# A change to a kernel

A Trainium2 kernel in raw Bass. Each change is traced through the code before it is run; then its result is given, and at the end why.

## The kernel

This version passes the check below. Parts that the changes do not touch are left out, as marked.

~~~python
from contextlib import ExitStack
import concourse.bass as bass
from concourse import mybir
F32 = mybir.dt.float32
F32R = mybir.dt.float32r
F16 = mybir.dt.float16
I32 = mybir.dt.int32
U32 = mybir.dt.uint32
ALU = mybir.AluOpType
ACT = mybir.ActivationFunctionType
AX = mybir.AxisListType
P = 128
# ... lines 13 to 16 left out
def sem_chain(eng, sem, base, per=0, it=0, between=None):
    count = [base]
    def step(ins):
        if ins is None:
            return count[0]
        count[0] += 1
        ins.then_inc(sem, 1)
        if between:
            between()
        eng.wait_ge(sem, it * per + count[0])
        return count[0]
    return step
def build_block(nc, x, Wq, Wk, Wkg1, Wkg2, bkg2, Wv, Wg, bg, Wo, ln1_w, ln2_w, W1, W3, W2,
                router_w, expert_bias, gate_proj, up_proj, down_proj, out):
    B, L, D = x.shape
    T = B * L
    NT = T // P
    TPB = L // P
    KC = D // P
    E, _, I = gate_proj.shape
    F = W1.shape[1]
    QK = Wq.shape[1]
    R = Wkg1.shape[1]
    H = 16
    KD = QK // H
    HD = D // H
    DH = HD // KC
    KS = float(HD) ** -0.5
    NORMALIZER = 16.0
# ... lines 46 to 51 stand in the diff
    IC = 2
    assert QK == P and D == 2 * P and B * H * KD * HD == 4 * P * HD and L == 512
    QC, KCOL, ZC, VC, GC = 0, QK, 2 * QK, 3 * QK, 3 * QK + D
    WA = 3 * QK + 2 * D
    FT = [(c * P, min(P, F - c * P)) for c in range((F + P - 1) // P)]
    NF = len(FT)
    FULL = F // P * P
    REST = F - FULL
    assert 2 * REST == P
    HP = [slice(0, P)] * (NF - 1) + [slice(REST, P)]
    xr = x.rearrange("b l d -> (b l) d").rearrange("(t p) d -> p t d", p=P)
    outr = out.rearrange("b l d -> (b l) d").rearrange("(t p) d -> p t d", p=P)
    v_dram = nc.dram_tensor("v_scratch", (B, HD, H, L), F32, kind="Internal").ap()
    rows_dram = nc.dram_tensor("rows_scratch", (SLOTS, ROW), F32, kind="Internal").ap()
    y_dram = [nc.dram_tensor(f"y_scratch{i}", (T + P, D), F32, kind="Internal").ap() for i in range(2)]
    with ExitStack() as ctx:
        def sem(name):
            return ctx.enter_context(nc.semaphore(name))
        def sb(name, shape, dt, scope=ctx):
            return scope.enter_context(nc.sbuf_tensor(name, shape, dt))
        xn = sb("xn", [P, NT, D], F32)
        ident = sb("ident", [P, P], F32)
        ident16 = sb("ident16", [P, P], F16)
        slot_u = sb("slot_u", [P, TOP, NT], U32)
        tile_expert = sb("tile_expert", [1, SLOT_TILES], U32)
        ones16 = sb("ones16", [P, P], F16)
        before16 = sb("before16", [P, P], F16)
        sumk = sb("sumk", [P, 2 * P - H], F32)
        head_i = sb("head_i", [P, H], I32)
# ... lines 81 to 86 stand in the diff
        ln2 = sb("ln2", [P, KC], F32)
        bz = sb("bz", [P, 1], F32)
        bgT = sb("bgT", [P, KC], F32)
        eb = sb("eb", [P, E], F32)
        bst = sb("bst", [P, NT, 6], F32)
        mv = sb("mv", [P, NT, 2], F32)
        bz_neg = sb("bz_neg", [P, 1], F32)
# ... lines 94 to 98 left out
        lg = sb("lg", [P, NT, E], F32)
        w13_raw = sb("w13_raw", [P, KC, 2 * F], F32)
        att = ExitStack()
        q_sb = sb("q_sb", [P, T], F32, att)
        k_sb = sb("k_sb", [P, T], F32, att)
        a_sb = sb("a_sb", [P, T], F32, att)
        vrep = sb("vrep", [P, 2, 2, L], F32, att)
        kv = sb("kv", [P, 2, 2, L], F32, att)
        st = sb("st", [P, 2, 2, L], F32, att)
        qs = sb("qs", [P, 2, 2, L], F32, att)
        zrow_f = sb("zrow", [P, 2 * P + 32], F32, att)
        zrow = zrow_f[:, 0:ROW]
        sb("fill1", [P, KC * 2 * I - 2 * P - 32], F32, att)
        g_sb = sb("g_sb", [P, KC, T], F32, att)
        wo = sb("wo", [P, KC, D], F32, att)
        w13 = sb("w13", [P, 2, KC, 2 * F], F16, att)
        w2 = sb("w2", [P, NF, D], F32, att)
        pre = ExitStack()
        w_a = sb("w_a", [P, 2, KC, WA], F16, pre)
        rw = sb("rw", [P, 2, KC, E], F16, pre)
        pre1 = ExitStack()
        wa_raw = sb("wa_raw", [P, KC, WA], F32, pre1)
        wk2 = sb("wk2", [R, QK], F32, pre1)
# ... lines 122 to 127 left out
        def rsb(name, shape=(P, NT, E), dt=F32):
            return sb(name, list(shape), dt, rt)
        mx = rsb("mx", (P, NT))
        m8 = rsb("m8", (P, NT, 8))
        gt = rsb("gt")
        eq = rsb("eq")
        need = rsb("need", (P, NT))
        eqc = rsb("eqc")
        Msel = rsb("Msel")
        M16 = rsb("M16", dt=F16)
        ex = rsb("ex")
        sm = rsb("sm", (P, NT))
        wgt = rsb("wgt")
        tot = rsb("tot", (P, E, NT))
        inc = rsb("inc", (P, E, NT))
        over = rsb("over", (P, E, NT))
        ntl = rsb("ntl", (P, E))
        ntc = rsb("ntc", (P, E))
        base = rsb("base", (P, E))
        slot = rsb("slot")
        cnt = rsb("cnt")
# ... lines 149 to 154 stand in the diff
        sg = sb("sg", [P, 2, L], F32, att)
        h_mlp = sb("h_mlp", [P, NF, L], F32, att)
        sb("fill_rt", [P, 640], F32, att)
        rows = sb("rows", [P, NT, ROW], F32, att)
        oT = sb("oT", [P, KC, L], F32, att)
        pre2 = ExitStack()
# ... lines 161 to 165 left out
        sq = sb("sq", [P, TPB, D], F32, att)
        gs = sb("gs", [P, KC, L], F32, att)
# ... lines 168 to 171 left out
        on = sb("on", [P, TPB, D], F32, att)
        an2 = sb("an2", [P, TPB, D], F32, att)
        ghead = [sb(f"ghead{i}", [P, TPB * H], F32, att) for i in range(3)]
        grow = [sb(f"grow{i}", [P, TPB], F32, att) for i in range(4)]
        att.close()
        UN = 16
        w_gu_f = sb("w_gu", [P, E + 1, KC * 2 * I], F32)
        w_gu = w_gu_f[:, :, :].bitcast(F16).rearrange("p e (a c n) -> p e a c n", a=2, c=KC)
        gu_raw = w_gu_f[:, :, :].rearrange("p e (c n) -> p e c n", c=KC)
        X = sb("X", [P, UN, ROW], F32)
        sb("fill2", [P, KC * T + KC * D - UN * ROW], F32)
        xT = sb("xT", [P, 2, 2, KC, P], F16)
        y = sb("y", [P, UN, D], F32)
        sl = sb("sl", [P, 2, I], F32)
        h = sb("h", [P, 2, I], F32)
# ... lines 187 to 192 left out
        sum_ps = ctx.enter_context(nc.psum_tensor("sum_ps", [P, 2, 512], F32))
        PS = T0, T1 = [turn_ps[:, i, :] for i in range(2)]
        M = [mm_ps[:, i, :] for i in range(4)]
        O0, O1 = [sum_ps[:, i, :] for i in range(2)]
        K_BANK, A_BANK = M[3], O1
        NBANK = 3
# ... lines 199 to 206 stand in the diff
            row_dve row_rstd an2_ready tpn_ready an2hi_ready an2lo_ready gu_ready sg_ready hf_ready w2_ready xc_ready y_zero ew_ready ewh_ready wd_in xt_ready xh_ready xe_ready eg_ready sl_ready
            hm_ready ht_ready he_ready dn_ready ye_ready y_out0 y_out1 y_slots act_turn3 xr_in ysum_ready
            silu_ready tile_chain tiles_named fin_mul out_ready out_done""".split()}
        y_out = [s["y_out0"], s["y_out1"]]
        x_in = [sem(f"row_in{i}") for i in range(UN)]
        raw_in = [sem(f"raw_in{i}") for i in range(E // 2)]
        vr_in = [s["vr_in0"], s["vr_in1"]]
        vt_out = [s["vt_out0"], s["vt_out1"]]
        def rsqrt_seed(step, r, v, magic=RSQRT_MAGIC):
            step(nc.vector.tensor_scalar(r.bitcast(I32), v.bitcast(I32), 1, None, ALU.logical_shift_right))
            nc_i = nc.vector.tensor_scalar(r.bitcast(I32), r.bitcast(I32), -1.0, float(magic), ALU.mult, ALU.add)
            return nc_i
        def rsqrt_newton_neg(step, r, neg_half_v, t):
            for n in range(NEWTON):
                step(nc.vector.tensor_tensor(t, r, r, ALU.mult))
                step(nc.vector.tensor_tensor(t, t, neg_half_v, ALU.mult))
                ins = nc.vector.scalar_tensor_tensor(out=r, in0=t, scalar=1.5, in1=r, op0=ALU.add, op1=ALU.mult)
# ... lines 224 to 226 left out
        xq = [s[f"x_in{c}"] for c in range(B)]
# ... lines 228 to 246 left out
        def outs_at(u):
            return [(1 + m // OUTS, m % OUTS) for m in range(STEP_ENDS[u - 1] if u else 0, STEP_ENDS[u])]
        def turned_before(p, i):
            return p + 1 if i == G0_OUT and p < B - 1 else None
        def triple(pe, out_ap, pairs):
            for n, (lhsT, rhs) in enumerate(pairs):
# ... lines 253 to 258 stand in the diff
        QUARTER = P // 4
        PER = QUARTER // H
        def value_dim(u, j):
            n = 2 * u + j
            return n // DH * DH + n % 4 * PER + n % DH // 4
        def wait(eng, sem_, value):
            if not isinstance(value, int) or value > 0:
                eng.wait_ge(sem_, value)
        def turns(eng, step_fn):
            batch = lambda i: i if 0 <= i < B else None
            for it in range(1, B + 2):
                for u in range(U):
                    step_fn(batch(it), batch(it - 1), batch(it - 2), u)
        head4 = lambda ap: ap.rearrange("p (t h) -> p t h", t=TPB)
        def attention_over(eng):
            eng.wait_ge(s["xc_ready"], 2 * B + 2)
        GROUPS = SLOT_TILES // UN
        def expert(eng, t):
            return eng.value_load(tile_expert[0:1, bass.ds(t, 1)], min_val=0, max_val=E - 1)
# ... lines 278 to 282 left out
        def experts_at(c, u):
            if not isinstance(c, int):
                return ()
            e = (c - B + 2) * U + u - 1
# ... lines 287 to 289 left out
        def _(sp):
            def load_x(c):
                sp.dma_start(xn[:, c * TPB:(c + 1) * TPB, :], xr[:, c * TPB:(c + 1) * TPB, :]).then_inc(xq[c], 16)
            load_x(0)
            for w, col in ((Wv, VC), (Wg, GC)):
                sp.dma_start(wa_raw[:, :, col:col + D], w.rearrange("(c p) n -> p c n", p=P)).then_inc(s["wa_in"], 16)
            for w, col in ((Wq, QC), (Wk, KCOL)):
                sp.dma_start(wa_raw[:, :, col:col + QK], w.rearrange("(c p) n -> p c n", p=P)).then_inc(s["wa_in"], 16)
            for c in range(1, B):
                load_x(c)
            for i, w in enumerate((W1, W3)):
                w_rows = w.rearrange("(c p) n -> p c n", p=P)
                sp.dma_start(w13_raw[:, :, i * FULL:(i + 1) * FULL], w_rows[:, :, 0:FULL]).then_inc(s["w13_in"], 16)
                sp.dma_start(w13_raw[:, :, 2 * FULL + i * REST:2 * FULL + (i + 1) * REST],
                             w_rows[:, :, FULL:F]).then_inc(s["w13_in"], 16)
            for c in range(KC):
                sp.dma_start(wo[:, c, :], bass.AP(tensor=Wo.tensor, offset=Wo.offset + c * DH * D,
                                                      ap=[[D, DH], [HD * D, H], [1, D]])).then_inc(s["wo_in"], 16)
            nfull = F // P
            sp.dma_start(w2[:, 0:nfull, :], W2[0:nfull * P].rearrange("(c p) n -> p c n", p=P)).then_inc(s["w2_in"], 16)
            sp.dma_start(w2[HP[-1], nfull, :], W2[nfull * P:F]).then_inc(s["w2_in"], 16)
            sp.sem_inc(vt_out[0], 16)
            sp.sem_inc(vt_out[1], 16)
            def store_values(b, c):
                sp.wait_ge(s["vt_ready"], b * 2 + (c + 1))
                sp.dma_start(v_dram[bass.ds(b, 1), c * DH:(c + 1) * DH].rearrange("b d h l -> (b d h) l"),
                             vt[:, c, :]).then_inc(vt_out[c], 16)
            def load_values(b, u):
                if u == 0:
                    for c in range(2):
                        sp.wait_ge(vt_out[c], 16 * (b + 2))
                if b > 0 or u >= 2:
                    sp.wait_ge(s["kv_ready"], b * U + (u + 1))
                for j in range(2):
                    src = v_dram[bass.ds(b, 1), value_dim(u, j)].rearrange("b h l -> (b h) l")
                    sp.dma_start(vrep[:, u % 2, j, :], bass.AP(tensor=src.tensor, offset=src.offset,
# ... lines 326 to 329 left out
                load_values(0, u)
            for u in range(U):
                load_values((u + 2) // U, (u + 2) % U)
                for p, i in outs_at(u):
                    if i in (V0_OUT, V1_OUT):
                        store_values(p, i - V0_OUT)
            for b in range(1, B):
# ... lines 337 to 343 stand in the diff
                    sp.dma_start(gu_raw[:, e + 1, :, i * I:(i + 1) * I],
                                 w[e].rearrange("(c p) n -> p c n", p=P)).then_inc(raw_in[e // 2], 16)
            for e in range(E):
                load_gate_up(e)
            def load_down(e0, e1):
                sp.dma_start(wd[:, e0:e1, :, :].rearrange("p e i d -> p (e i) d"),
                             down_proj[e0:e1].rearrange("e (i p) d -> p (e i) d", p=HK)).then_inc(s["wd_in"], 16)
# ... lines 351 to 357 stand in the diff
            sp.wait_ge(s["gu_ready"], 2 * NF * B)
            load_down(E - 2, E)
            attention_over(sp)
            sp.dma_start(xback_f[:, :, :], xr).then_inc(s["xr_in"], 16)
            with sp.Fori(1, GROUPS) as g:
                for u in range(UN):
                    sp.wait_ge(s["y_slots"], g * UN + (u + 3))
                    load_rows(g, u)
            for i in range(2):
                sp.wait_ge(y_out[i], 16 * SLOT_TILES // 2)
            sp.wait_ge(s["eg_ready"], SLOT_TILES + 2)
            for c in range(PIECES):
                for i, dst in enumerate((ysum, ysum2)):
                    sp.dma_start(dst[c].rearrange("p (t d) -> p t d", t=TPP),
                                 y_dram[i].rearrange("(t p) d -> p t d", p=P)[:, c * TPP:(c + 1) * TPP, :])\
                        .then_inc(x_in[c], 16)
            for c in range(PIECES):
                sp.wait_ge(s["out_ready"], c + 1)
                sp.dma_start(outr[:, c * TPP:(c + 1) * TPP, :], ysum[c].rearrange("p (t d) -> p t d", t=TPP))\
                    .then_inc(s["out_done"], 16)
            sp.wait_ge(s["out_done"], 16 * PIECES)
        @block.gpsimd
        def _(pool):
            step = sem_chain(pool, s["pool_chain"], 0)
            step(nc.gpsimd.memset(zrow[:, :], 0.0))
            nc.gpsimd.iota(zrow[:, TOKEN_C:TOKEN_C + 1].bitcast(U32), pattern=[[0, 1]], base=T,
                           channel_multiplier=1).then_inc(s["zero_row"], 1)
            step(nc.gpsimd.iota(rows[:, :, TOKEN_C:TOKEN_C + 1].bitcast(U32), pattern=[[P, NT], [0, 1]], base=0,
                                channel_multiplier=1))
            for m in (ident, ident16):
                step(nc.gpsimd.memset(m[:, :], 0.0))
                step(nc.gpsimd.affine_select(out=m[:, :], in_=m[:, :], compare_op=ALU.not_equal, fill=1.0, base=0,
                                             pattern=[[-1, P]], channel_multiplier=1))
            step(nc.gpsimd.memset(ones16[:, :], 1.0))
            step(nc.gpsimd.affine_select(out=before16[:, :], in_=ones16[:, :], compare_op=ALU.is_gt, fill=0.0, base=0,
                                         pattern=[[1, P]], channel_multiplier=-1))
            step(nc.gpsimd.iota(head_i[:, :], pattern=[[-1, H]], base=H, channel_multiplier=1))
            step(nc.gpsimd.memset(sumk[:, :], 0.0))
            step(nc.gpsimd.memset(restart[:, :, :], 1.0))
            step(nc.gpsimd.memset(restart[:, :, 0:1], 0.0))
# ... lines 398 to 403 stand in the diff
                nc.gpsimd.tensor_scalar(rows[:, t, 0:D], xn[:, t, :], rsq[:, 1, t:t + 1], shift[:, 1, t:t + 1], ALU.mult,
                                        ALU.add).then_inc(s["an_ready"], 1)
            def decay_sum(p):
                pool.wait_ge(s["z_ready"], p + 1)
                nc.gpsimd.tensor_tensor(zr[:, :], zr[:, :], ze[:, :], ALU.add).then_inc(s["zs_ready"], 1)
            pool.wait_ge(s["ln_ready"], 1)
# ... lines 410 to 415 left out
            def product(a, u):
                pool.wait_ge(s["st_ready"], a * 2 * U + (2 * u + 6))
                pool.wait_ge(s["gla_used"], a * U + (u + 1))
                pool.sem_inc(s["pool_turn"], 1)
                nc.gpsimd.tensor_tensor(qs[:, u % 2, :, :], st[:, u % 2, :, :], pair_bc(q_sb[:, TOK(a)]),
                                        ALU.mult).then_inc(s["qs_ready"], 1)
            def mlp_weights(c, part):
                raw = w13_raw[:, c, :]
                if part == 0:
                    step(nc.gpsimd.tensor_scalar(raw, raw, ln2[:, c:c + 1], 1.0, ALU.mult, ALU.mult))
                if part == 1:
                    step(nc.gpsimd.tensor_scalar(w13[:, 0, c, :], raw, 1.0, 1.0, ALU.mult, ALU.mult))
                if part == 2:
                    step(nc.gpsimd.tensor_tensor(w13[:, 1, c, :], raw, w13[:, 0, c, :], ALU.subtract))
            pool.sem_inc(s["qs_ready"], 2)
            pool.wait_ge(s["evac_act"], ACT_NTH[Q_OUT])
            pool.wait_ge(s["w13_in"], 64)
            pool.wait_ge(s["small_in"], 16 * NSMALL)
            for u in range(U):
                for p, i in outs_at(u):
                    if i == Z_OUT:
                        decay_sum(p)
                product(0, u)
                if 1 <= u <= 3 * KC:
# ... lines 440 to 463 stand in the diff
                pool.wait_ge(s["ye_ready"], g * UN + (u + 3))
                wait(pool, y_out[u % 2], g * (16 * UN // 2) + 16 * (u // 2))
                pool.sem_inc(s["y_slots"], 1)
                nc.gpsimd.indirect_dma_start(
                    y_dram[u % 2], bass.IndirectOffsetOnAxis(ap=X[:, u, TOKEN_C:TOKEN_C + 1].bitcast(U32), axis=0),
                    y[:, u, :], None, compute_op=ALU.add).then_inc(y_out[u % 2], 16)
# ... lines 470 to 475 left out
            for c in range(PIECES):
                pool.wait_ge(s["fin_mul"], c + 1)
                nc.gpsimd.tensor_tensor(ysum[c], ysum[c], xback[c], ALU.add).then_inc(s["out_ready"], 1)
        @block.scalar
        def _(act):
            chain = sem_chain(act, s["act_chain"], 0)
# ... lines 482 to 484 left out
            with nc.allow_non_contiguous_dma(reason="a few hundred numbers"):
                act.dma_start(ln1[:, :], ln1_w.rearrange("(c p) -> p c", p=P)).then_inc(s["small_in"], 16)
                act.dma_start(ln2[:, :], ln2_w.rearrange("(c p) -> p c", p=P)).then_inc(s["small_in"], 16)
                def strided(w, offset, ap):
                    return bass.AP(tensor=w.tensor, offset=w.offset + offset, ap=ap)
# ... lines 490 to 492 left out
                act.dma_start(eb[:, :], expert_bias.rearrange("(a e) -> a e", a=1).to_broadcast((P, E))).then_inc(s["small_in"], 16)
# ... lines 494 to 506 left out
            def zero(rows, sem_):
                n, w = rows.shape[0] // P, rows.shape[1]
                act.dma_start(rows.rearrange("(n p) c -> p n c", p=P),
                              zrow[:, 0:w].rearrange("p (a c) -> p a c", a=1).to_broadcast((P, n, w))).then_inc(s[sem_], 16)
            def high_rows(p):
                for c in range(KC):
                    act.wait_ge(s["tp_ready"], p * KC + (c + 1))
                    if p >= 2:
                        act.wait_ge(s["proj_ready"], (p - 1) * OUTS)
                    nc.scalar.activation(anT[:, p % 2, 0, c, :], PS[c], ACT.Copy).then_inc(s["anhi_ready"], 1)
            def decay(p):
                act.wait_ge(s["zs_ready"], p + 1)
                nc.scalar.activation(A_BANK if p == 0 else a_sb[:, TOK(p)], zr[:, :], ACT.Exp,
                                     scale=-1.0 / NORMALIZER).then_inc(s["a_bank"] if p == 0 else s["a_ready"], 1)
            def take_out(p, i):
# ... lines 522 to 525 left out
                act.wait_ge(s["proj_ready"], p * OUTS + (i + 1))
                if i == Z_OUT:
                    nc.scalar.activation(zr[:, :], bank_of(p, i), ACT.Relu, scale=-1.0, bias=bz_neg[:, 0:1])
                    nc.scalar.activation(ze[:, :], bank_of(p, i), ACT.Abs, bias=bz[:, 0:1]).then_inc(s["evac_act"], 1)
                    act.wait_ge(s["evac_act"], len(ACT_NTH) * p + 1)
                    nc.scalar.activation(ze[:, :], ze[:, :], ACT.Exp, scale=-1.0).then_inc(s["act_chain"], 1)
                    act.wait_ge(s["act_chain"], p + 1)
                    nc.scalar.activation(ze[:, :], ze[:, :], ACT.Ln, bias=1.0).then_inc(s["z_ready"], 1)
                if i == K_OUT and p == 0:
                    nc.scalar.activation(K_BANK, bank_of(p, i), ACT.Copy).then_inc(s["evac_act"], 1)
                    act.sem_inc(s["k_bank"], 1)
                if i == K_OUT and p > 0:
                    nc.scalar.activation(k_sb[:, TOK(p)], bank_of(p, i), ACT.Copy).then_inc(s["evac_act"], 1)
                if i == Q_OUT:
                    nc.scalar.activation(q_sb[:, TOK(p)], bank_of(p, i), ACT.Copy).then_inc(s["evac_act"], 1)
                if i in (G0_OUT, G1_OUT):
                    c = i - G0_OUT
                    nc.scalar.activation(g_sb[:, c, TOK(p)], bank_of(p, i), ACT.Identity,
                                         bias=bgT[:, c:c + 1]).then_inc(s["evac_act"], 1)
            def fill_bank(bank, src, a, ready):
                nc.scalar.activation(bank, src[:, TOK(a)], ACT.Copy).then_inc(s[ready], 1)
            def value_half(a, half):
                act.wait_ge(s["gla_used"], a * U + (2 + (8 if half else 4)))
# ... lines 549 to 556 left out
            high_rows(1)
            for u in range(U):
                for p, i in outs_at(u):
                    if turned_before(p, i):
                        high_rows(turned_before(p, i))
                    take_out(p, i)
                for t in (2 * u, 2 * u + 1):
# ... lines 564 to 570 stand in the diff
                    act.wait_ge(s["ex_in"], 1)
                    nc.scalar.activation(ex[:, :, :], prod[:, :, :], ACT.Exp).then_inc(s["exp_ready"], 1)
                    act.wait_ge(s["exp_ready"], 1)
                    nc.scalar.preload_act_table(ACT.Silu)
            act.wait_ge(s["evac_act"], len(ACT_NTH) * B)
            act.wait_ge(s["a_ready"], B - 1)
            def next_banks(a):
                act.wait_ge(s["kv_ready"], (a + 1) * U + 2)
                fill_bank(K_BANK, k_sb, a + 1, "k_bank")
                act.wait_ge(s["st_ready"], (a + 1) * 2 * U + 4)
# ... lines 581 to 594 left out
            def step_fn(a, b, c, u):
                if b == 0:
                    half, n = u % (U // 2), -(-(NT + 1) // (U // 2))
                    zero(y_dram[u // (U // 2)][half * n * P:min((half + 1) * n, NT + 1) * P], "y_zero")
                if c is not None and u < NF:
                    gate_silu(c, u)
                if b is not None:
# ... lines 602 to 626 left out
                if a is not None and u == U - 1 and a + 1 < B:
                    next_banks(a)
                if b is not None and u == 7:
# ... lines 630 to 634 left out
                if a is not None and u in (4, 7):
                    value_half(a, int(u == 7))
                if c == B - 1 and u == U - 1:
# ... lines 638 to 644 left out
            act.wait_ge(s["act_turn"], 4 * B)
# ... lines 646 to 648 left out
            def tile_silu(g, u):
# ... lines 650 to 652 left out
                nc.scalar.activation(sl[:, u % 2, :], M[u % 2][:, 0:I], ACT.Silu, scale=X[:, u, SCALE_C:SCALE_C + 1])\
# ... lines 654 to 660 left out
            def tile_out(g, u):
# ... lines 662 to 666 left out
                nc.scalar.activation(y[:, u, :], sum_ps[:, u % 2, 0:D], ACT.Copy, scale=X[:, u, bass.ds(e + WEIGHT_C, 1)])\
# ... lines 668 to 692 left out
        def _(dve):
            step = sem_chain(dve, s["dve_chain"], 0)
# ... lines 695 to 699 left out
            def scales(t0, t1, stats):
# ... lines 701 to 705 left out
                nc.vector.tensor_scalar(nhalf[:, 0, ts], var[:, ts], -0.5, -0.5 * EPS, ALU.mult, ALU.add)\
                    .then_inc(s["ln_chain"], 1)
                step(nc.vector.tensor_scalar(nhalf[:, 1, ts], var[:, ts], -0.5 * (1.0 + EPS), -0.5 * EPS * EPS, ALU.mult, ALU.add))
                step(rsqrt_seed(step, rsq[:, :, ts], nhalf[:, :, ts], NEG_HALF_MAGIC))
                step(rsqrt_newton_neg(step, rsq[:, :, ts], nhalf[:, :, ts], rsq_t[:, :, ts]))
                step(nc.vector.scalar_tensor_tensor(
                    out=shift[:, :, ts], in0=rsq[:, :, ts], scalar=-1.0,
                    in1=mv[:, ts, 0:1].rearrange("p t a -> p a t").to_broadcast((P, 2, t1 - t0)), op0=ALU.mult, op1=ALU.mult))
                dve.sem_inc(s["ln_ready"], 1)
                step(nc.vector.tensor_tensor(ctmp[:, ts], rsq[:, 0, ts], rsq[:, 1, ts], ALU.mult))
                step(nc.vector.scalar_tensor_tensor(
                    out=rows[:, ts, SCALE_C:SCALE_C + 1].rearrange("p t a -> p (t a)"), in0=ctmp[:, ts], scalar=-2.0,
                    in1=nhalf[:, 1, ts], op0=ALU.mult, op1=ALU.mult))
# ... lines 719 to 722 left out
            nc.vector.tensor_reduce(wv_mean[:, :, :], wv, AX.X, ALU.add).then_inc(s["wv_mean"], 1)
            dve.wait_ge(s["wv_mean"], 1)
            nc.vector.tensor_scalar(wv_mean[:, :, :], wv_mean[:, :, :], -1.0 / HD, None, ALU.mult).then_inc(s["wv_mean"], 1)
            dve.wait_ge(s["wv_mean"], 2)
            nc.vector.tensor_tensor(wv, wv, wv_mean[:, :, :].rearrange("p c (h a) -> p c h a", a=1)
                                    .to_broadcast((P, KC, H, HD)), ALU.add).then_inc(s["wv_ready"], 1)
# ... lines 729 to 731 left out
            nc.vector.tensor_scalar(bz_neg[:, :], bz[:, :], -1.0, None, ALU.mult).then_inc(s["bz_neg"], 1)
            dve.wait_ge(s["wv_ready"], 1)
            n = 0
            for c in range(KC):
                for (lo_ap, in_ap), (hi_ap, _) in zip(wparts(c, 1), wparts(c, 0)):
                    n += 1
                    dve.wait_ge(s["wprep_act"], n)
                    for w in range(2):
                        nc.vector.scalar_tensor_tensor(out=lo_ap[:, w], in0=in_ap[:, w], scalar=ln1[:, c:c + 1], in1=hi_ap[:, w],
                                                       op0=ALU.mult, op1=ALU.subtract).then_inc(s["wprep_dve"], 1)
            n += KC
            dve.wait_ge(s["wprep_act"], n)
            for c in range(KC):
                nc.vector.scalar_tensor_tensor(out=hk_view(w_a[:, 1, c, ZC:ZC + QK], False), in0=hk_view(Zp[:, c, :], True),
                                               scalar=ln1[:, c:c + 1], in1=hk_view(w_a[:, 0, c, ZC:ZC + QK], False),
                                               op0=ALU.mult, op1=ALU.subtract).then_inc(s["wprep_dve"], 1)
            dve.wait_ge(s["wprep_act"], n + 1)
            nc.vector.tensor_tensor(rw[:, 1, :, :], RWp, rw[:, 0, :, :], ALU.subtract).then_inc(s["wprep_dve"], 1)
            def low_rows(p):
                for c in range(KC):
                    dve.wait_ge(s["anhi_ready"], p * KC + (c + 1))
                    nc.vector.tensor_tensor(anT[:, p % 2, 1, c, :], PS[c], anT[:, p % 2, 0, c, :],
                                            ALU.subtract).then_inc(s["anlo_ready"], 1)
            def take_out(p, i):
                if i not in DVE_NTH:
                    return
                dve.wait_ge(s["proj_ready"], p * OUTS + (i + 1))
                if i == LG_OUT:
                    ts = slice(p * TPB, (p + 1) * TPB)
                    nc.vector.tensor_tensor(lg[:, ts, :], bank_of(p, i)[:, 0:TPB * E].rearrange("p (t e) -> p t e", e=E),
                                            rows[:, ts, SCALE_C:SCALE_C + 1].to_broadcast((P, TPB, E)),
                                            ALU.mult).then_inc(s["evac_dve"], 1)
                if i in (V0_OUT, V1_OUT):
                    c = i - V0_OUT
                    dve.wait_ge(vt_out[c], 16 * (p + 1))
                    nc.vector.tensor_copy(vt[:, c, :], bank_of(p, i)).then_inc(s["evac_dve"], 1)
                    dve.wait_ge(s["evac_dve"], len(DVE_NTH) * p + DVE_NTH[i])
# ... lines 769 to 772 left out
            nc.vector.tensor_scalar(sumk[:, P - H:P], head_m[:, :], 0.0, KS, ALU.is_equal, ALU.mult).then_inc(s["const_dve"], 1)
            for c in range(1, B):
# ... lines 775 to 781 left out
            def recurrence(a, u):
                r = u % 2
                dve.wait_ge(vr_in[r], a * 16 * U + 32 * (u // 2 + 1))
                dve.wait_ge(s["st_ready"], a * 2 * U + (2 * u + 2))
                if u == 0:
                    dve.wait_ge(s["k_bank"], a + 1)
                nc.vector.tensor_tensor(kv[:, r, :, :], vrep[:, r, :, :], pair_bc(K_BANK),
                                        ALU.mult).then_inc(s["kv_ready"], 1)
                yield
                dve.wait_ge(s["kv_ready"], a * U + (u + 3))
                dve.wait_ge(s["qs_ready"], a * U + (u + 1))
                if u == 0:
                    dve.wait_ge(s["a_bank"], a + 1)
                for j in range(2):
                    nc.vector.tensor_tensor_scan(st[:, r, j, :], A_BANK, kv[:, r, j, :], 0.0,
                                                 ALU.mult, ALU.add).then_inc(s["st_ready"], 1)
# ... lines 798 to 800 left out
            for u in range(FIRST):
                for _ in recurrence(0, u):
# ... lines 803 to 812 left out
            step = sem_chain(dve, s["dve_chain"], step(None), between=lambda: next(beside, None))
            dve.wait_ge(s["proj_ready"], OUTS * B)
            dve.wait_ge(s["evac_dve"], len(DVE_NTH) * B)
            step(nc.vector.tensor_tensor(lg[:, :, :], lg[:, :, :],
                                         eb[:, :].rearrange("p (a e) -> p a e", a=1).to_broadcast((P, NT, E)), ALU.add))
            nc.vector.tensor_reduce(mx[:, :], lg[:, :, :], AX.X, ALU.max).then_inc(s["dve_max"], 1)
# ... lines 819 to 821 left out
            un = lambda ap: ap.rearrange("p (t a) -> p t a", a=1).to_broadcast((P, NT, E))
            flat = lambda ap: ap.rearrange("p t e -> p (t e)")
            nc.vector.tensor_tensor(prod[:, :, :], lg[:, :, :], un(mx[:, :]), ALU.subtract).then_inc(s["ex_in"], 1)
            v4 = m8[:, :, TOP - 1:TOP].to_broadcast((P, NT, E))
            step(nc.vector.tensor_tensor(gt[:, :, :], lg[:, :, :], v4, ALU.is_gt))
            step(nc.vector.tensor_tensor(eq[:, :, :], lg[:, :, :], v4, ALU.is_equal))
            step(nc.vector.tensor_reduce(need[:, :], gt[:, :, :], AX.X, ALU.add))
            step(nc.vector.tensor_scalar(need[:, :], need[:, :], -1.0, float(TOP), ALU.mult, ALU.add))
            step(nc.vector.tensor_tensor_scan(flat(eqc[:, :, :]), flat(restart[:, :, :]), flat(eq[:, :, :]), 0.0,
                                              ALU.mult, ALU.add))
            step(nc.vector.tensor_tensor(eqc[:, :, :], eqc[:, :, :], un(need[:, :]), ALU.is_le))
            step(nc.vector.tensor_tensor(eq[:, :, :], eq[:, :, :], eqc[:, :, :], ALU.mult))
            step(nc.vector.tensor_tensor(Msel[:, :, :], gt[:, :, :], eq[:, :, :], ALU.add))
            nc.vector.tensor_copy(M16[:, :, :], Msel[:, :, :]).then_inc(s["m16_ready"], 1)
            dve.wait_ge(s["exp_ready"], 1)
            step(nc.vector.tensor_tensor(wgt[:, :, :], ex[:, :, :], Msel[:, :, :], ALU.mult))
            step(nc.vector.tensor_reduce(sm[:, :], wgt[:, :, :], AX.X, ALU.add))
            step(nc.vector.reciprocal(sm[:, :], sm[:, :]))
            step(nc.vector.tensor_tensor(rows[:, :, WEIGHT_C:ROW], wgt[:, :, :], un(sm[:, :]), ALU.mult))
            dve.wait_ge(s["cum_ready"], 1)
            CUM = M[0][:, 0:NT * E].rearrange("p (t e) -> p t e", e=E)
            TOT = M[0][:, NT * E:2 * NT * E].rearrange("p (t e) -> p e t", e=E)
            step(nc.vector.tensor_copy(tot[:, :, :], TOT))
            step(nc.vector.tensor_tensor_scan(flat(inc[:, :, :]), flat(restart[:, :, :]), flat(tot[:, :, :]), 0.0,
                                              ALU.mult, ALU.add))
            step(nc.vector.tensor_tensor(over[:, :, :], inc[:, :, NT - 1:NT].to_broadcast((P, E, NT)),
                                         steps128[:, :, :], ALU.is_gt))
            step(nc.vector.tensor_reduce(ntl[:, :], over[:, :, :], AX.X, ALU.add))
# ... lines 850 to 855 stand in the diff
                                         base[:, :].rearrange("p (a e) -> p a e", a=1).to_broadcast((P, NT, E)), ALU.add))
            step(nc.vector.tensor_tensor_scan(flat(cnt[:, :, :]), flat(restart[:, :, :]), flat(Msel[:, :, :]), 0.0,
                                              ALU.mult, ALU.add))
            for j in range(TOP):
                step(nc.vector.scalar_tensor_tensor(out=pick[:, :, :], in0=cnt[:, :, :], scalar=float(j + 1),
                                                    in1=Msel[:, :, :], op0=ALU.is_equal, op1=ALU.mult))
# ... lines 862 to 867 stand in the diff
                                             ntc[0:1, :].rearrange("p (a e) -> p a e", a=1).to_broadcast((1, SLOT_TILES, E)),
                                             tile_no[:, :].rearrange("p (t a) -> p t a", a=1).to_broadcast((1, SLOT_TILES, E)),
                                             ALU.is_le))
                step(nc.vector.tensor_reduce(own1[:, :], owner[:, :, :], AX.X, ALU.add))
                nc.vector.tensor_scalar(tile_expert[:, 0:SLOT_TILES], own1[:, :], float(E - 1), None, ALU.min)\
                    .then_inc(s["tiles_named"], 1)
            for _ in beside:
                pass
            dve.wait_ge(s["route_ready"], 1)
            for c in range(2):
                dve.wait_ge(vt_out[c], 16 * (B + 1))
            dve.sem_inc(s["hf_ready"], 2)
            dve.sem_inc(s["xc_ready"], 2)
            def split_low(c, u):
                for e in experts_at(c, u - 1):
                    dve.wait_ge(s["ewh_ready"], e + 1)
                    nc.vector.tensor_tensor(w_gu[:, e, 1, :, :], gu_raw[:, e + 1, :, :], w_gu[:, e, 0, :, :],
                                            ALU.subtract).then_inc(s["ew_ready"], 1)
            dve.sem_inc(s["xe_ready"], 2)
            def rows_out(g, u):
                dve.wait_ge(s["xh_ready"], g * UN + (u + 3))
                nc.vector.tensor_tensor(xT[:, u % 2, 1, :, :].rearrange("p c n -> p (c n)"), PS[u % 2][:, 0:KC * P],
                                        xT[:, u % 2, 0, :, :].rearrange("p c n -> p (c n)"), ALU.subtract).then_inc(s["xe_ready"], 1)
            def gated(c, m):
# ... lines 892 to 896 left out
                nc.vector.tensor_tensor(h_mlp[HP[m], m, :], up[HP[m], :], sg[HP[m], m % 2, :],
                                        ALU.mult).then_inc(s["hf_ready"], 1)
            AHEAD = {0: (0, 1), 1: (2,), 2: (3,), 3: ()}
            def add_mlp(c):
                for i in range(2):
                    dve.wait_ge(s["w2_ready"], c * 2 + (i + 3))
                    xt = xn[:, TILES(c, 2 * i, 2), :].rearrange("p t d -> p (t d)")
                    nc.vector.tensor_tensor(xt, M[(2 * NF - 1 + i) % NBANK], xt, ALU.add).then_inc(s["xc_ready"], 1)
            def step_fn(a, b, c, u):
                if a == 1 and u == 0:
                    pass
                elif a is not None:
                    for ahead in AHEAD.get(u, (u,)):
                        for _ in recurrence(a, ahead):
# ... lines 911 to 917 left out
                if b is not None:
                    if u == 2:
                        chain = sem_chain(dve, s["head_dve"], 0, 4 + 3 * NEWTON, b)
                        dve.wait_ge(s["sq_ready"], b * 2 + 2)
                        chain(nc.vector.tensor_reduce(ghead[0][:, :], sq[:, :, :].rearrange("p t (h d) -> p (t h) d", d=HD),
                                                      AX.X, ALU.add))
                        chain(nc.vector.tensor_scalar(ghead[0][:, :], ghead[0][:, :], -0.5 / HD, -0.5 * EPS, ALU.mult, ALU.add))
                        chain(rsqrt_seed(chain, ghead[1][:, :], ghead[0][:, :], NEG_HALF_MAGIC))
                        chain(rsqrt_newton_neg(chain, ghead[1][:, :], ghead[0][:, :], ghead[2][:, :]))
                    if u == 3:
                        for i in range(2):
                            nc.vector.tensor_tensor(
# ... lines 930 to 932 left out
                                .to_broadcast((P, 2, HD, H)), ALU.mult).then_inc(s["on_ready"], 1)
                    if u == 6:
                        for i in range(2):
                            dve.wait_ge(s["wo_ready"], b * 2 + (i + 1))
                            xt = xn[:, TILES(b, 2 * i, 2), :].rearrange("p t d -> p (t d)")
                            nc.vector.tensor_tensor(xt, PS[i], xt, ALU.add).then_inc(s["xb_ready"], 1)
                    if u == 6:
                        chain = sem_chain(dve, s["row_dve"], 0, 2 + 3 * NEWTON, b)
                        dve.wait_ge(s["ms_ready"], b * 4 + 4)
                        chain(nc.vector.tensor_scalar(grow[0][:, :], grow[3][:, :], -0.5 / D, -0.5 * EPS, ALU.mult, ALU.add))
# ... lines 943 to 945 left out
                    if u == 7:
                        for i in range(KC):
                            dve.wait_ge(s["an2hi_ready"], b * KC + (i + 1))
                            nc.vector.tensor_tensor(an2T[:, 1, i, :], PS[i], an2T[:, 0, i, :],
                                                    ALU.subtract).then_inc(s["an2lo_ready"], 1)
                if c is not None:
# ... lines 952 to 954 left out
                if b is not None and u == 4:
                    dve.wait_ge(s["gs_ready"], b + 1)
                    for i in range(2):
                        dve.wait_ge(s["tpb_ready"], b * 2 + (i + 1))
                        nc.vector.tensor_tensor(gs[:, i, :], PS[i], gs[:, i, :], ALU.mult).then_inc(s["og_ready"], 1)
                if c is not None:
                    if u == 7 and isinstance(c, int) and c == B - 1:
# ... lines 962 to 964 left out
                    if u == 7 and c == B - 1:
# ... lines 966 to 969 left out
            def hidden(g, u):
                dve.wait_ge(s["sl_ready"], g * UN + (u + 1))
                dve.wait_ge(s["ht_ready"], g * UN + (u + 1))
                nc.vector.scalar_tensor_tensor(out=h[:, u % 2, :], in0=M[u % 2][:, I:2 * I], scalar=X[:, u, SCALE_C:SCALE_C + 1],
                                               in1=sl[:, u % 2, :], op0=ALU.mult, op1=ALU.mult).then_inc(s["hm_ready"], 1)
# ... lines 975 to 984 left out
            def scaled(c):
                dve.wait_ge(s["silu_ready"], c + 1)
                nc.vector.tensor_tensor(ysum[c], ysum2[c], xn[:, c * TPP:(c + 1) * TPP, :].rearrange("p t d -> p (t d)"),
                                        ALU.mult).then_inc(s["fin_mul"], 1)
            for c in range(PIECES):
                dve.wait_ge(x_in[c], 16 * GROUPS + 32)
                nc.vector.tensor_tensor(ysum[c], ysum[c], ysum2[c], ALU.add).then_inc(s["ysum_ready"], 1)
# ... lines 992 to 995 left out
        def _(pe):
# ... lines 997 to 1010 left out
            def turn_rows(p):
                wait(pe, s["anlo_ready"], p * KC)
                for t in range(TPB):
                    pe.wait_ge(s["an_ready"], p * TPB + (t + 1))
                    for c in range(KC):
                        last = nc.tensor.transpose(PS[c][:, t * P:(t + 1) * P], rows[:, p * TPB + t, c * P:(c + 1) * P], ident[:, :])
                        if t == TPB - 1:
                            last.then_inc(s["tp_ready"], 1)
            def project(p, i):
# ... lines 1020 to 1022 left out
                if q >= 0 and before in ACT_NTH:
                    pe.wait_ge(s["evac_act"], len(ACT_NTH) * q + ACT_NTH[before])
                if q >= 0 and before in DVE_NTH:
                    pe.wait_ge(s["evac_dve"], len(DVE_NTH) * q + DVE_NTH[before])
# ... lines 1027 to 1036 left out
                last.then_inc(s["proj_ready"], 1)
            def read_out(a, u):
                pe.wait_ge(s["qs_ready"], a * U + (u + 3))
# ... lines 1040 to 1053 left out
            for u in range(U):
# ... lines 1055 to 1058 left out
                if u == U - 1:
                    pe.wait_ge(s["m16_ready"], 1)
                    pe.wait_ge(s["evac_act"], len(ACT_NTH) * B)
                    sel = M16[:, :, :].rearrange("p t e -> p (t e)")
                    nc.tensor.matmul(M[0][:, 0:NT * E], before16[:, :], sel, start=True, stop=True)
                    nc.tensor.matmul(M[0][:, NT * E:2 * NT * E], ones16[:, :], sel, start=True, stop=True).then_inc(s["cum_ready"], 1)
                if u > 0:
                    read_out(0, u - 1)
            read_out(0, U - 1)
            def transpose_rows(g, u):
                pe.wait_ge(x_in[u], 16 * (g + 1))
                pe.wait_ge(s["xe_ready"], g * UN + (u + 1))
                for n in range(KC):
                    last = nc.tensor.transpose(PS[u % 2][:, n * P:(n + 1) * P], X[:, u, n * P:(n + 1) * P], ident[:, :])
                last.then_inc(s["xt_ready"], 1)
            def w2_products(c, u):
                if isinstance(c, int) and c == B - 1 and u == 6:
                    pe.wait_ge(s["an2lo_ready"], KC * B)
# ... lines 1077 to 1083 left out
            def gate_up_mlp(c, m):
                if m == 0:
                    pe.wait_ge(s["an2lo_ready"], c * KC + KC)
                    pe.wait_ge(s["xc_ready"], c * 2 + 2)
                    if c == 0:
                        pe.wait_ge(s["route_ready"], 1)
# ... lines 1090 to 1101 left out
            def step_fn(a, b, c, u):
                if c is not None and u < NF:
                    gate_up_mlp(c, u)
                if a is not None and u > 0:
                    read_out(a, u - 1)
                if b is not None:
# ... lines 1108 to 1121 left out
                    if u == 5:
                        pe.wait_ge(s["og_ready"], b * 2 + 2)
                        if b == 0:
                            pe.wait_ge(s["wo_in"], 16 * KC)
                            pe.wait_ge(s["w2_in"], 32)
# ... lines 1127 to 1138 left out
                if c is not None and u >= NF:
                    w2_products(c, u)
                if a is not None and u == U - 1:
# ... lines 1142 to 1149 left out
            def gate_up(g, u, e):
# ... lines 1151 to 1153 left out
                triple(pe, M[u % 2][:, 0:2 * I],
                       [(xT[:, u % 2, hl, kc, :], w_gu[:, bass.ds(e, 1), wl, kc, :].rearrange("p a n -> p (a n)"))
# ... lines 1156 to 1162 left out
            def down(g, u, e):
                pe.wait_ge(s["he_ready"], g * UN + (u + 3))
                pe.wait_ge(s["ye_ready"], g * UN + (u + 1))
                triple(pe, sum_ps[:, u % 2, 0:D],
                       [(hT[:, u % 2, i, :], wd[:, bass.ds(e, 1), i, :].rearrange("p a n -> p (a n)")) for i in range(IC)])\
# ... lines 1168 to 1212 left out
~~~

## The check

Each version is built for the chip and then run in the instruction-level simulator with its race detector on. The run must end, and the outputs must be finite and agree with the reference within bounds. A version can fail by a data race, a semaphore race, a deadlock, NaN or inf, wrong values, a read of memory that it has not written, or a refusal by the build. The simulator fills memory that was never written with NaN and refuses most reads of bytes that still belong to an earlier tile.

## Change 1, to the kernel above

~~~diff
--- before.py
+++ after.py
@@ -46,6 +46,9 @@
     TOP = 4
     SLOT_TILES = -(-(T * TOP // P + E - 1) // 4) * 4
     SLOTS = SLOT_TILES * P
+    PADS = SLOTS - T * TOP
+    NPAD = PADS // P
+    assert PADS % P == 0
     ROW = D + 2 + E
     SCALE_C, TOKEN_C, WEIGHT_C = D, D + 1, D + 2
     HK = I // 2
@@ -81,6 +84,8 @@
         head_m = sb("head_m", [P, H], I32)
         restart = sb("restart", [P, NT, E], F32)
         one_e = sb("one_e", [P, E], F32)
+        pad_no = sb("pad_no", [P, NPAD], F32)
+        pad_u = sb("pad_u", [P, NPAD], U32)
         steps128 = sb("steps128", [P, E, NT], F32)
         tile_no = sb("tile_no", [1, SLOT_TILES], F32)
         ln1 = sb("ln1", [P, KC], F32)
@@ -149,6 +154,10 @@
         pick = rsb("pick")
         prod = rsb("prod")
         slot_f = rsb("slot_f", (P, TOP, NT))
+        held = rsb("held", (P, E))
+        pads_to = rsb("pads_to", (P, E))
+        past = rsb("past", (P, NPAD, E))
+        pad_f = rsb("pad_f", (P, NPAD))
         rt.close()
         pre.close()
         an2T = sb("an2T", [P, 2, KC, L], F16, att)
@@ -199,8 +208,8 @@
         s = {n: sem(n) for n in """
             const_pool const_dve x_in0 x_in1 x_in2 x_in3 wa_in wz_in small_in stats ln_chain ln_ready
             an_ready anhi_ready anlo_ready xn_ready wk1_t wk1_copied wz_ready rw_t wprep_act wprep_dve w13_in
-            wo_in w2_in zero_fill tp_ready proj_ready evac_act evac_dve z_ready zs_ready
-            a_ready dve_chain pool_chain act_chain exp_ready m16_ready cum_ready route_ready ex_in
+            wo_in w2_in tp_ready proj_ready evac_act evac_dve z_ready zs_ready
+            a_ready dve_chain pool_chain act_chain exp_ready m16_ready cum_ready route_ready pads_ready ex_in
             scatter zero_row bz_neg wv_mean wv_ready dve_max vt_ready vt_out0 vt_out1 prep_done vr_in0 vr_in1
             k_bank a_bank kv_ready st_ready qs_ready gla_used oT_evac pool_turn act_turn tpo_ready sq_ready
             head_dve on_ready tpb_ready gs_ready og_ready wo_ready xb_ready ms_ready
@@ -253,6 +262,7 @@
                 last = nc.tensor.matmul(out_ap, lhsT, rhs, start=(n == 0), stop=(n == len(pairs) - 1))
             return last
         U = HD // 2
+        SCATTER_FROM = 2
         TOK = lambda b: bass.ds(b * L, L)
         TILES = lambda b, i=0, n=TPB: bass.ds(b * TPB + i, n)
         pair_bc = lambda ap: ap.rearrange("p (a l) -> p a l", a=1).to_broadcast((P, 2, L))
@@ -337,7 +347,6 @@
                 for u in range(2 if b == 1 else 0, U):
                     load_values(b, u)
             sp.wait_ge(s["gla_used"], U * B + 2)
-            sp.wait_ge(s["zero_fill"], 16 * NT)
             sp.wait_ge(s["y_zero"], 16 * U)
             def load_gate_up(e):
                 for i, w in enumerate((gate_proj, up_proj)):
@@ -351,7 +360,7 @@
             def load_rows(g, u):
                 sp.dma_start(X[:, u, :], rows_dram[bass.ds((g * UN + u) * P, P), :]).then_inc(x_in[u], 16)
             sp.wait_ge(s["tpn_ready"], KC * B)
-            sp.wait_ge(s["scatter"], 16 * NT * TOP)
+            sp.wait_ge(s["scatter"], 16 * (NT * TOP + NPAD))
             for u in range(UN):
                 load_rows(0, u)
             load_down(0, E - 2)
@@ -398,6 +407,8 @@
             step(nc.gpsimd.memset(one_e[:, :], 1.0))
             step(nc.gpsimd.iota(steps128[:, :, :], pattern=[[0, E], [P, NT]], base=0, channel_multiplier=0,
                                 allow_small_or_imprecise_dtypes=True))
+            step(nc.gpsimd.iota(pad_no[:, :], pattern=[[P, NPAD]], base=0, channel_multiplier=1,
+                                allow_small_or_imprecise_dtypes=True))
             nc.gpsimd.iota(tile_no[:, :], pattern=[[1, SLOT_TILES]], base=0, channel_multiplier=0,
                            allow_small_or_imprecise_dtypes=True).then_inc(s["const_pool"], 1)
             def normed_rows(t):
@@ -440,24 +451,34 @@
                     mlp_weights((u - 1) // 3, (u - 1) % 3)
             pool.sem_inc(s["prep_done"], 1)
             scatters = iter([(t, j) for t in range(NT) for j in range(TOP)])
+            pads = iter(range(NPAD))
             def scatter(n):
                 for _, (t, j) in zip(range(n), scatters):
                     nc.gpsimd.indirect_dma_start(
                         rows_dram, bass.IndirectOffsetOnAxis(ap=slot_u[:, j, t:t + 1], axis=0),
                         rows[:, t, :], None).then_inc(s["scatter"], 16)
+            def scatter_pads(n):
+                for _, i in zip(range(n), pads):
+                    nc.gpsimd.indirect_dma_start(
+                        rows_dram, bass.IndirectOffsetOnAxis(ap=pad_u[:, i:i + 1], axis=0),
+                        zrow[:, :], None).then_inc(s["scatter"], 16)
             def step_fn(a, b, c, u):
                 if a is not None:
                     if u == 0:
                         pool.wait_ge(s["evac_act"], len(ACT_NTH) * a + ACT_NTH[Q_OUT])
                     product(a, u)
-                if b == 0 and u == 0:
+                if b == 0 and u == SCATTER_FROM:
                     pool.wait_ge(s["route_ready"], 1)
-                    pool.wait_ge(s["zero_fill"], 16 * NT)
-                if b is not None:
+                if b == 1 and u == 0:
+                    pool.wait_ge(s["pads_ready"], 1)
+                if b is not None and (b > 0 or u >= SCATTER_FROM):
                     scatter(2)
+                if b == B - 1 and u < U // 2:
+                    scatter(2)
+                    scatter_pads(-(-NPAD // (U // 2)))
             turns(pool, step_fn)
             pool.wait_ge(s["pool_turn"], U * B)
-            pool.wait_ge(s["scatter"], 16 * NT * TOP)
+            pool.wait_ge(s["scatter"], 16 * (NT * TOP + NPAD))
             pool.sem_inc(s["y_slots"], UN)
             pool.wait_ge(s["y_zero"], 16 * U)
             def add_out(g, u):
@@ -564,7 +585,6 @@
                     act.wait_ge(s["an_ready"], t + 1)
                     nc.scalar.activation(xn[:, t, :], xn[:, t, :], ACT.Identity, scale=rsq[:, 0, t:t + 1],
                                          bias=shift[:, 0, t:t + 1]).then_inc(s["xn_ready"], 1)
-                    zero(rows_dram[t * (SLOTS // NT):(t + 1) * (SLOTS // NT)], "zero_fill")
                 if u == 4:
                     value_half(0, 0)
                 if u == 5:
@@ -850,6 +870,11 @@
             step(nc.vector.tensor_tensor_scan(ntc[:, :], one_e[:, :], ntl[:, :], 0.0, ALU.mult, ALU.add))
             step(nc.vector.tensor_tensor(base[:, :], ntc[:, :], ntl[:, :], ALU.subtract))
             step(nc.vector.tensor_scalar(base[:, :], base[:, :], float(P), None, ALU.mult))
+            step(nc.vector.tensor_tensor_scan(held[:, :], one_e[:, :], inc[:, :, NT - 1:NT].rearrange("p e a -> p (e a)"), 0.0,
+                                              ALU.mult, ALU.add))
+            step(nc.vector.tensor_tensor(pads_to[:, :], base[:, :], held[:, :], ALU.subtract))
+            step(nc.vector.tensor_copy(held[:, :], inc[:, :, NT - 1:NT].rearrange("p e a -> p (e a)")))
+            step(nc.vector.tensor_tensor(pads_to[:, :], pads_to[:, :], held[:, :], ALU.add))
             step(nc.vector.tensor_tensor(inc[:, :, :], inc[:, :, :], tot[:, :, :], ALU.subtract))
             step(nc.vector.tensor_tensor(slot[:, :, :], CUM, inc[:, :, :].rearrange("p e t -> p t e"), ALU.add))
             step(nc.vector.tensor_tensor(slot[:, :, :], slot[:, :, :],
@@ -862,6 +887,13 @@
                 step(nc.vector.tensor_tensor(prod[:, :, :], pick[:, :, :], slot[:, :, :], ALU.mult))
                 step(nc.vector.tensor_reduce(slot_f[:, j, :], prod[:, :, :], AX.X, ALU.add))
             nc.vector.tensor_copy(slot_u[:, :, :], slot_f[:, :, :]).then_inc(s["route_ready"], 1)
+            of_e = lambda ap: ap.rearrange("p (a e) -> p a e", a=1).to_broadcast((P, NPAD, E))
+            step(nc.vector.tensor_tensor(past[:, :, :], of_e(pads_to[:, :]),
+                                         pad_no[:, :].rearrange("p (i a) -> p i a", a=1).to_broadcast((P, NPAD, E)), ALU.is_le))
+            step(nc.vector.tensor_tensor(past[:, :, :], past[:, :, :], of_e(held[:, :]), ALU.mult))
+            step(nc.vector.tensor_reduce(pad_f[:, :], past[:, :, :], AX.X, ALU.add))
+            step(nc.vector.tensor_tensor(pad_f[:, :], pad_f[:, :], pad_no[:, :], ALU.add))
+            nc.vector.tensor_copy(pad_u[:, :], pad_f[:, :]).then_inc(s["pads_ready"], 1)
             def name_tiles():
                 step = sem_chain(dve, s["tile_chain"], 0)
                 step(nc.vector.tensor_tensor(owner[:, :, :],
~~~

### Trace

1. The diff, hunk by hunk.
 - Constants PADS, NPAD and an assert.
 - Permanent `pad_no` and `pad_u`.
 - Four new `rsb` tensors before `rt.close()`: `held`, `pads_to`, `past`, `pad_f`.
 - Semaphore `zero_fill` leaves, `pads_ready` comes.
 - `SCATTER_FROM = 2`.
 - SP drops its `zero_fill` wait, and its scatter wait grows by NPAD.
 - Pool gains an iota for `pad_no`.
 - Pool scatters later, scatters pad rows from `zrow`, and its final wait grows.
 - ACT drops the zero DMA into `rows_dram`.
 - DVE computes `held` and `pads_to`, and after `route_ready` computes `past`, `pad_f` and `pad_u`.

2. Sizes. The assert `B * H * KD * HD == 4 * P * HD` with QK = P gives B = 4, so T = 2048, NT = 16 and TPB = 4. D = 256, H = 16, HD = 16, U = 8. `restart` is zero every E flat elements, yet it also restarts `tot` laid out as [E, NT], so E = 16. SLOT_TILES = ceil(79/4)*4 = 80, SLOTS = 10240, PADS = 2048, NPAD = 16. The new assert holds. ROW = 274 floats = 1096 bytes.

3. Does the arithmetic name each pad slot once? `inc[:, :, NT-1]` is read before `tot` is subtracted from it, so it is the expert's count. The scan makes `held` the inclusive sum. `pads_to = base - held`, then `held` becomes the count and is added, so `pads_to` is the number of pads before expert e. For pad i, the counts of all experts with `pads_to <= i` are summed and i is added. Take counts 100 and 130. Pads before are 0 and 28, pad 0 goes to slot 100, pad 27 to 127, and pad 28 to 28+230 = 258, which is the first hole after 128+130. Pads beyond the last expert land at 8192+i, up to 10239. The formula is right, and float32 is exact at this size.

4. Do the scatter counts close? b = 0 issues at u = 2..7, giving 12. b = 1 and b = 2 give 16 each, making 44. At b = 3, u = 0..3 gives 4 each, reaching 60, and u = 4, 5 brings 64, after which the iterator is empty. Pads are 4 at each of u = 0..3, giving 16. The total is 80 DMAs, matching `16 * (NT * TOP + NPAD)`. No wait on `zero_fill` remains in the printed lines, and its incrementing DMA is gone too. `pads_ready` is incremented once and awaited at b = 1. These counts end without a stall.

5. Is every row of `rows_dram` written? 8192 token rows and 2048 pad rows are disjoint and cover it. SP reads only after the full count. The former order between zeroing and scatter is no longer needed, since no row is written twice.

6. Operand rules for the new instructions: the DVE operands are all SBUF with 16-wide float32 rows. `pad_u` is U32 written by `tensor_copy` from float32, as `slot_u` is. The indirect offset is `[P, 1]`. Each dependent DVE pair goes through `step`, which waits. Nothing refuses here.

7. Where do the new `rsb` tensors lie? `rt` is stacked above `pre`, and both are closed before `an2T`, so the later `att` tensors reuse those bytes. Taking offsets from the start of `pre`: `w_a` is 2*2*896*2 = 7168 and `rw` is 128, so `rt` starts no lower than 7296. Lines 122 to 127 are left out and could only raise that start.
 - Thirteen tensors of 1024 bytes (gt, eq, eqc, Msel, ex, wgt, tot, inc, over, slot, cnt, pick, prod) = 13312.
 - m8 and M16 at 512 each bring 14336.
 - Six of 64 (mx, need, sm, ntl, ntc, base) bring 14720.
 - `slot_f` brings 14976.
 The old end is 7296 + 14976 = 22272. The new tensors are `held` at 22272, `pads_to` at 22336, `past` at 22400 to 23424, and `pad_f` at 23424 to 23488.

8. Where does `rows` start? After `pre.close()`: `an2T` 4096, `sg` 4096, `h_mlp` NF*2048, `fill_rt` 2560. `w2_products` is called only for `u >= NF` and tests `u == 6`, so NF is at most 6. With NF = 5 `rows` would start at 20992, inside the old `rt`, whose `prod` and `slot_f` are written while `rows` is live; the passing kernel rules that out. NF = 6 gives 4096 + 4096 + 12288 + 2560 = 23040. The old end of 22272 stayed below it by 768 bytes. The growth is 64 + 64 + 1024 + 64 = 1216 bytes, and `fill_rt` keeps 640 floats. The new end of 23488 passes 23040 by 448 bytes. The last 384 bytes of `past` and all of `pad_f` lie on `rows[:, 0, 0:112]`.

9. Is `rows[:, 0]` live then? Pool wrote it in `normed_rows`, and it is the source of the first scatters, `(t, j) = (0, 0) .. (0, 3)`, with `rows[:, t, :]`. Pool issues them at b = 0, u = 2 and 3, after `pool.wait_ge(s["route_ready"], 1)`. On DVE, `route_ready` is incremented by the copy into `slot_u`, and only afterwards come the writes to `past` and `pad_f`. Pool waits for `pads_ready` only at `b == 1 and u == 0`, and DVE waits on no scatter before writing `past`. So the DMA reads of `rows[:, 0, 0:112]` and the DVE writes have no order between them. If the DVE wins, the first 112 features of token tile 0 become zeros, counts and pad numbers, which would also give wrong expert inputs.

10. Could something close it indirectly? Pool waits at b = 0 on `evac_act` of an earlier phase and on `st_ready` and `gla_used` for a = 1. The `st_ready` increments come from DVE recurrence steps. Some run as `beside` between chain steps, and `AHEAD` with `if a == 1 and u == 0: pass` shows the first of batch 1 were already done there, so for the early u they need not follow the pad steps. Even if a later wait does order them, the order would put the overwrite before the read, which corrupts the rows instead of saving them. No path keeps the data whole.

11. Other places. `sg` and `h_mlp` end at 20480, below the new tensors. `zrow` is written by Pool long before the pad scatters and stays in `att` until after them, and `X` loads wait for the full scatter count. `pad_no` is written before `const_pool`; the DVE wait for that is in left-out lines.

12. Weighing: the pad formula, counts and coverage hold, but the grown routing scratch runs 448 bytes into `rows`, which is being scattered. The detector meets unordered DVE writes and DMA reads of the same SBUF bytes; wrong values come second. Forecast: a data race.

Verdict before the run: it fails with a data race (chance of passing: 12 in 100).

### Result

The version read memory that it had not written, or went out of bounds.

~~~text
RuntimeError: Attempt to read data for sbuf tensor rows (id: 88) accessed memory that's potentially conflicting with
  - past (line 74, 
~~~

## Trying a fix

Steps 7 to 9 found it: the message, cut after `past (line 74, `, names the `past` bytes lying on `rows`. The routing scratch must not grow, so the four names reuse dead scratch. Likewise, likely, `gu_raw[:, E]` lies on `zrow`: `load_gate_up(E - 1)` must await the scatters.

~~~diff
--- before.py
+++ after.py
@@ -155,8 +155,9 @@
         prod = rsb("prod")
         slot_f = rsb("slot_f", (P, TOP, NT))
-        held = rsb("held", (P, E))
-        pads_to = rsb("pads_to", (P, E))
-        past = rsb("past", (P, NPAD, E))
-        pad_f = rsb("pad_f", (P, NPAD))
+        assert NPAD <= NT
+        held = ntl
+        pads_to = gt[:, 0, :]
+        past = prod[:, 0:NPAD, :]
+        pad_f = need[:, 0:NPAD]
         rt.close()
         pre.close()
@@ -354,4 +355,6 @@
                                  w[e].rearrange("(c p) n -> p c n", p=P)).then_inc(raw_in[e // 2], 16)
             for e in range(E):
+                if e == E - 1:
+                    sp.wait_ge(s["scatter"], 16 * (NT * TOP + NPAD))
                 load_gate_up(e)
             def load_down(e0, e1):
~~~

The scratch returns to its old end, below `rows`. `ntl`, `gt`, `prod` and `need` have had their last readers, each behind a chain wait, and `exp_ready` covers the ACT read of `prod`. The wait on all 80 scatters keeps `zrow` until the last gate load. Pool issues them without needing that load, so no stall is seen. The remaining risk is another overlay or consumer in a left-out line; a pass is likelier. Chance of passing: 82 in 100.

The patched version passed the check.

The pass bears out reusing the scratch; the patched version was not run on a chip. It cures the overlap and keeps the change's pad scatters. The added `scatter` wait, untested alone and resting on the unprinted `I`, gives up overlap of the last gate load with the scatters. "must not grow" is too strong: by the trace's sums at most 768 bytes were spare, and a larger `fill_rt` is another place, if later overlays allow.

## Why change 1 failed

The deciding rule is the simulator's, stated with the check: it refuses most reads of bytes that another tensor has taken. Before the change the spare bytes under `fill_rt` kept the routing scratch short of the token rows, so DVE had no routing scratch to write there while Pool still had them to scatter.

A chip would be harmed too (not run): the DVE writes come before the scatters, so by the trace's sums at least the first 112 features of token tile 0 become pad arithmetic.

The trace in hindsight. Step 9's "have no order between them" is false, and step 12 built on it: "The detector meets unordered DVE writes and DMA reads". Pool's first scatters, at b = 0 and u = 2, follow `product(1, 2)`, whose `st_ready` wait needs `recurrence(1, 2)` if the semaphore starts 4 ahead, as the printed waits imply (that increment is left out). `AHEAD` puts that recurrence in DVE's turn u = 1, after the pad steps, so the writes come before the reads.

Step 10's "for the early u they need not follow the pad steps" holds only for u = 0 and 1, and the scatters start at u = 2. Its "No path keeps the data whole" is right.

Step 11 wrongly cleared `zrow`: the wait of the `X` loads is real, but "stays in `att` until after them" is likely false. By the sizes of the fillers (`I` is not printed) the bytes of `zrow` likely lie under the seventeenth slab of `w_gu_f`, not under `X`. SP would fill that slab in `load_gate_up(15)` after `gla_used` and `y_zero`, before its scatter wait, while `scatter_pads` reads `zrow` at b = 3. The older kernel had no such late reader: its `zero_fill` and `y_zero` waits covered the DMAs that read `zrow`. No run showed this second fault; the patched version waits for all scatters before that load.

To carry over. When scratch tensors are added to a closed scope whose bytes later tensors reuse, add up the new end against the next live tensor; a read there can be refused as foreign bytes even where the accesses are ordered. When an old constant gets later readers, check what overwrites its bytes and which waits cover those readers.
